# A change to a kernel

A Trainium2 kernel in raw Bass. Each change is traced through the code before it is run; then its result is given, and at the end why.

## The inputs

From the reference program:

~~~python
kernel_name = 'mk_macaron_d1_jaxref_r8_7b8864'
_drawn_inputs = setup_inputs
def setup_inputs(seed: int=0):
    np.random.seed(seed)
    _w = jnp.asarray
    def _L0_attn_setup():
        import jax, jax.numpy as jnp
        import numpy as np
        B, S, E, H, G = (2, 256, 256, 16, 4)
        D = E // H
        key = jax.random.key(seed)
        ks = jax.random.split(key, 7)
        scale = 1.0 / np.sqrt(E)
        x = jax.random.normal(ks[0], (B, S, E), dtype=jnp.float32)
        Wq = jax.random.normal(ks[1], (H, E, D), dtype=jnp.float32) * scale
        bq = jax.random.normal(ks[2], (H, D), dtype=jnp.float32) * 0.02
        Wk = jax.random.normal(ks[3], (G, E, D), dtype=jnp.float32) * scale
        bk = jax.random.normal(ks[4], (G, D), dtype=jnp.float32) * 0.02
        Wv = jax.random.normal(ks[5], (G, E, D), dtype=jnp.float32) * scale
        bv = jax.random.normal(ks[6], (G, D), dtype=jnp.float32) * 0.02
        return {'x': x, 'Wq': Wq, 'bq': bq, 'Wk': Wk, 'bk': bk, 'Wv': Wv, 'bv': bv}
    _L0_attn_in = _L0_attn_setup()
    def _L0_ffn_setup():
        import jax, jax.numpy as jnp
        import numpy as np
        H, I, E = (256, 512, 8)
        B, S = (2, 256)
        key = jax.random.key(seed)
        ks = jax.random.split(key, 5)
        scale = 0.02
        return {'hidden_states': jax.random.normal(ks[0], (B, S, H), dtype=jnp.float32), 'router_w': jax.random.normal(ks[1], (H, E), dtype=jnp.float32) * scale, 'gate_w': jax.random.normal(ks[2], (E, H, I), dtype=jnp.float32) * scale, 'up_w': jax.random.normal(ks[3], (E, H, I), dtype=jnp.float32) * scale, 'down_w': jax.random.normal(ks[4], (E, I, H), dtype=jnp.float32) * scale}
    _L0_ffn_in = _L0_ffn_setup()
    _d = {'L0_attn_x': _L0_attn_in['x'], 'L0_attn_Wq': _L0_attn_in['Wq'], 'L0_attn_bq': _L0_attn_in['bq'], 'L0_attn_Wk': _L0_attn_in['Wk'], 'L0_attn_bk': _L0_attn_in['bk'], 'L0_attn_Wv': _L0_attn_in['Wv'], 'L0_attn_bv': _L0_attn_in['bv'], 'L0_ffn_router_w': _L0_ffn_in['router_w'], 'L0_ffn_gate_w': _L0_ffn_in['gate_w'], 'L0_ffn_up_w': _L0_ffn_in['up_w'], 'L0_ffn_down_w': _L0_ffn_in['down_w']}
    _x0 = _d['L0_attn_x']
    _d['L0_attn_x'] = jax.random.normal(jax.random.fold_in(jax.random.key(seed), 1), (8, 256, 256), dtype=_x0.dtype)
    del _x0
    return _d
def setup_inputs(seed=0):
    import zlib
    import numpy as np
    out = dict(_drawn_inputs(seed))
    spreads = {}
    factors = {'L0_attn_bq': 8.0,
     'L0_attn_bk': 8.0,
     'L0_ffn_router_w': 4.376,
     'L0_ffn_gate_w': 4.08,
     'L0_ffn_up_w': 4.045,
     'L0_ffn_down_w': 4.043}
    for name, (base, spread) in spreads.items():
        noise = np.random.default_rng([zlib.crc32(name.encode()), seed]).standard_normal(out[name].shape)
        drawn = base * np.exp(spread * noise) if base else spread * noise
        out[name] = jnp.asarray(drawn.astype(out[name].dtype))
    for name, factor in factors.items():
        out[name] = (out[name] * factor).astype(out[name].dtype)
    return out
~~~

## The kernel

This version passes the check below. Parts that the changes do not touch are left out, as marked.

~~~python
from contextlib import ExitStack
import concourse.bass as bass
import numpy as np
from concourse import mybir
F32 = mybir.dt.float32
BF16 = mybir.dt.bfloat16
I32 = mybir.dt.int32
ALU = mybir.AluOpType
ACT = mybir.ActivationFunctionType
AX = mybir.AxisListType
P = 128
B, S, H = 8, 256, 256
T = B * S
NT = T // P
C = H // P
TB = S // P
NE, I = 8, 512
IC = I // P
BA = 5
TA = TB * BA
NO = 14
SUB = 32
NQ = P // SUB
NP = 2 * NE + 1
MIX = 15
NSB = NE + NO
NS = 2 * NE + NO
WE = 3 * C * I
NH, NG, D = 16, 4, 16
HG = NH // NG
PAD = 2 * T
EPS = 1e-5
RSQRT_MAGIC = float(0x5F3759DF)
NEG = -1e30
Q_PART = (0, 0, 0, 2, 1, 1)
K_PART = (2, 1, 0, 0, 0, 1)
KROWS = len(Q_PART) * D
EARLY = 3
WARM = 10
WARM_ARM = 8
WARM_REST = 6
DOUBLE = 5
FIRST_HALF = 2 * NG
AHEAD = NG + 3
SCORES = 3 * NG + 3
WARM_FRONT = 7
WARM_WAIT = 12
PHASE_TILES = ((0, TA), (TA, NT))
NV = 11
XG, OB, QB, VB = NE, 4, 3, 4
FIRST_B = (5, 6)
FIRST = 5
STAGE = 8
SLOTS = 4
LOGIT_BANK = (3, 0, 0)
LOGIT_ROUNDS = ((0, 4), (4, 5), (5, 8))
SIDE = (0, 2)
FINAL = B - 1
NQV = 4
QW = 64
NQB = S // QW
LATE = NH // 4 * B - 7
CONST = {"ident": P, "desc": NE, "lower": NE * NE, "srow": NSB, "base": NE, "end": NE, "over": NE, "prow": 1, "pick": 2 * P // 4}
CONST_AT = dict(zip(CONST, np.cumsum([0] + list(CONST.values())[:-1]).tolist()))
CONST_N = sum(CONST.values())
CONSTB = {"identb": P, "before": P, "ones": P, "iota": P, "toks": NT * 2, "mask": HG * P}
CONSTB_AT = dict(zip(CONSTB, np.cumsum([0] + list(CONSTB.values())[:-1]).tolist()))
CONSTB_N = sum(CONSTB.values())
def split_partitions(a, n):
    (row, p), *cols = a.ap
    return bass.AP(a.tensor, a.offset, [[row * (p // n), n], [row, p // n], [1, int(np.prod([c for _, c in cols]))]])
def chunk(n):
    if n < FIRST_HALF:
        return divmod(n, 2)
    if n < 3 * NG:
        return n - FIRST_HALF, 2
    return divmod(n, 3)
def chunks(n, u):
    at = 3 * (n + AHEAD) + u
    return range(at, at + 1) if at < 3 * NG * B else ()
def tile_of(p):
    return p if p < MIX or p >= NP else 2 * NE if p == MIX else p - 1
def mixed(p):
    return p == MIX or p >= NP
def mixed_before(p):
    return (p > MIX) + max(p - NP, 0)
def constants():
    p = np.arange(P)
    f = np.zeros((P, CONST_N), np.float32)
    b = np.zeros((P, CONSTB_N), np.float32)
    def put(a, at, name, v):
        v = np.asarray(v, np.float32).reshape(-1, np.asarray(v).shape[-1])
        a[:, at[name]:at[name] + v.shape[1]] = v
    put(f, CONST_AT, "ident", np.eye(P))
    put(f, CONST_AT, "desc", NE - np.arange(NE)[None])
    put(f, CONST_AT, "lower", (np.arange(NE)[None, :] < np.arange(NE)[:, None]).reshape(1, -1))
    put(f, CONST_AT, "srow", np.arange(NSB)[None])
    put(f, CONST_AT, "base", P * np.arange(NE)[None])
    put(f, CONST_AT, "end", P * (np.arange(NE)[None] + 1))
    put(f, CONST_AT, "over", P * (NE - 1 - np.arange(NE)[None]))
    put(f, CONST_AT, "prow", p[:, None])
    col = np.arange(2 * P // 4)
    put(f, CONST_AT, "pick", (p[:, None] % P // 32 % TB == col[None] // NE % TB) &
        (p[:, None] % 32 // NE == col[None] // (TB * NE)) & (p[:, None] % NE == col[None] % NE))
    toks = np.zeros((P, NT, 2))
    toks[:, :, 0] = P * np.arange(NT)[None] - PAD
    toks[:, :, 1] = p[:, None]
    put(b, CONSTB_AT, "toks", toks.reshape(P, -1))
    put(b, CONSTB_AT, "identb", np.eye(P))
    put(b, CONSTB_AT, "before", p[:, None] < p[None, :])
    put(b, CONSTB_AT, "ones", np.ones((1, P)))
    put(b, CONSTB_AT, "iota", p[None, :])
    half = np.arange(QW)
    put(b, CONSTB_AT, "mask", np.tile(np.where(half[None, :] > half[:, None], NEG, 0.0), (P // QW, HG * P // QW)))
    return f, b
def macaron(nc, x, wq, bq, wkv, bk, bv, router, wall, constf, constb, onerow,
            out):
    with ExitStack() as ctx:
        def sb(name, shape, dt=F32):
            return ctx.enter_context(nc.sbuf_tensor(name, shape, dt))
        def sem(name):
            return ctx.enter_context(nc.semaphore(name))
        def dram(name, shape, dt=F32):
            return nc.dram_tensor(name, shape, dt).ap()
        rows = dram("rows", (T, H))
        x2d = dram("x2d", (T, H))
        ffn_out = [x2d, out]
        W = sb("W", [P, NE * WE])
        xnrT = sb("xnrT", [P, C, S])
        wr = sb("wr", [P, C, NE])
        wrc = sb("wrc", [P, C, NE])
        wq_s = sb("wq_s", [P, C, NH * D])
        wkv_s = sb("wkv_s", [P, C, 2 * NG * D])
        bq_s = sb("bq_s", [P, 2])
        bk_s = sb("bk_s", [NG * D, 1])
        bv_s = sb("bv_s", [P, NG * D])
        cf = sb("cf", [P, CONST_N])
        cb = sb("cb", [P, CONSTB_N], BF16)
        bn = sb("bn", [P, NT, 6])
        mv = sb("mv", [P, NT, 2])
        ve = sb("ve", [P, NT])
        hv = sb("hv", [P, NT], I32)
        rs = sb("rs", [P, NT], I32)
        nw = sb("nw", [P, NT])
        lg = sb("lg", [P, NT, NE])
        sg = sb("sg", [P, NT, NE])
        pay = sb("pay", [P, NT, 3])
        eq = sb("eq", [P, NT, NE])
        pm = sb("pm", [P, NT])
        oh = sb("oh", [P, NT, NE], BF16)
        pr = sb("pr", [P, NT, 3])
        vals = sb("vals", [P, NT, NV], BF16)
        rk = sb("rk", [P, NT, NE])
        rg = sb("rg", [P, NT, NE])
        pa = sb("pa", [P, TA], BF16)
        pos = sb("pos", [P, NT])
        gone = sb("gone", [P, TA])
        na = sb("na", [P, 2, NE])
        rem = sb("rem", [P, 2, NE])
        no = sb("no", [P, NE], I32)
        lw = sb("lw", [P, NE, NE])
        bt = sb("bt", [P, 9, NE])
        tl = sb("tl", [P, NE], I32)
        eq4 = sb("eq4", [P, NQ, NE])
        ef4 = sb("ef4", [P, 2, NQ])
        widx = sb("widx", [P, NQ], I32)
        eg = sb("eg", [1, NO - 1, NE])
        ef = sb("ef", [1, 2, NO - 1])
        eoff = sb("eoff", [1, NO], I32)
        ip = sb("ip", [P, 3, NT], I32)
        jt = sb("jt", [P, NT])
        rb = sb("rb", [P, NT], BF16)
        J = sb("J", [P, NT, NSB], BF16)
        R1 = sb("R1", [P, NT, P], BF16)
        JV = sb("JV", [P, 2 * 3 * S], BF16)
        V1 = JV[:, 0:TA * NV * NE].rearrange("p (t k e) -> p t k e", t=TA, k=NV)
        sl = sb("sl", [P, NV, NSB])
        tf = sb("tf", [P, NSB])
        sidx = sb("sidx", [P, NS], I32)
        gidx = sb("gidx", [P, NS], I32)
        ms = sb("ms", [P, 3, NS])
        half = QB * NH * S // 2
        full = QB * (NH + NG) * S // 2
        shapes = (("xt", (NT, H)), ("q32", (NQB, 2, QW)), ("qr", (NQB, 2, QW)), ("qp", (2, 3, S)), ("xn", (2, TB, H)),
                  ("xnT", (2, C, S)), ("PT", (2, 3 * 512)))
        area = sb("area", [P, full + sum(int(np.prod(d)) for _, d in shapes)])
        views, at_ = {}, full
        for name, d in shapes:
            n = int(np.prod(d))
            names = "abc"[:len(d)]
            views[name] = area[:, at_:at_ + n].rearrange(f"p ({' '.join(names)}) -> p {' '.join(names)}",
                                                         **dict(zip(names, d)))
            at_ += n
        xt, q32, qr, xn, xnT, PT = (views[name] for name in ("xt", "q32", "qr", "xn", "xnT", "PT"))
        PTf = PT.rearrange("p a b -> p (a b)")
        qp = views["qp"].rearrange("p a b c -> p (a b c)").bitcast(BF16).rearrange(
            "p (r k i m q) -> p r k i m q", r=2, k=3, i=NQB, m=2)
        stage = area[:, half:half + NQ * WE].rearrange("p (q n) -> p q n", q=NQ)
        avg = area[:, 0:P]
        zeros = PTf[:, 4 * I:5 * I]
        def part(at, *shape):
            n = int(np.prod(shape))
            names = "abc"[:len(shape)]
            v = area[:, at:at + n]
            if len(shape) > 1:
                v = v.rearrange(f"p ({' '.join(names)}) -> p {' '.join(names)}",
                                **dict(zip(names, shape)))
            return v, at + n
        xT, used = part(0, 2, C, P)
        xs, used = part(used, 2, H)
        sil, used = part(used, 2, I)
        hT, used = part(used, 2, IC, P)
        ob, used = part(used, OB, H)
        xg, used = part((QB - 1) * NH * S // 2, XG, H)
        k32 = sb("k32", [NG * D, S])
        kr = sb("kr", [NG * D, S])
        vT = sb("vT", [P, S])
        kp = JV[0:NG * D, 0:2 * 3 * S].rearrange("p (r k s) -> p r k s", r=2, k=3)
        Qs = area[:, 0:half].bitcast(BF16).rearrange("p (r h i n) -> p r h i n", r=QB, h=NH // 2, i=NQB)
        Ks = area[:, half:full].bitcast(BF16).rearrange("p (r h s) -> p r h s", r=QB, h=NG)
        V = sb("V", [P, VB, TB, NG, 2 * D])
        mxa = sb("mxa", [P, 2, NH // 2, NQB])
        nmx = sb("nmx", [P, NH // 2, NQB], BF16)
        mT = sb("mT", [NH // 2 * NQB, P], BF16)
        fin = sb("fin", [1, 2])
        hh = PTf[:, 4 * I:6 * I].rearrange("p (r i) -> p r i", r=2)
        J1 = PTf[:, 0:NT * NV * NSB // 2].bitcast(BF16).rearrange("p (t k j) -> p t k j", t=NT, k=NV)
        OT = sb("OT", [P, 2, S])
        wide = xnrT[:].rearrange("p c s -> p (c s)")[:, 0:C * SLOTS * 32].rearrange("p (c q n) -> p c q n", c=C, q=SLOTS)
        turned = OT
        own = xnrT
        rc = sb("rc", [P, TB, HG])
        at = sb("at", [P, TB, HG * D])
        bank = [ctx.enter_context(nc.psum_tensor(f"bank{i}", [P, 512], F32)) for i in range(8)]
        bankm = bank[6][:, 0:P].bitcast(BF16)
        def cst(name):
            return cf[:, CONST_AT[name]:CONST_AT[name] + CONST[name]]
        def cstb(name):
            return cb[:, CONSTB_AT[name]:CONSTB_AT[name] + CONSTB[name]]
        ident, identb = cst("ident"), cstb("identb")
        rsf = rs[:].bitcast(F32)
        s_x = [sem(f"s_x{b}") for b in range(B)]
        s_cf = sem("s_cf")
        s_wr = sem("s_wr")
        s_cb = sem("s_cb")
        s_zero = sem("s_zero")
        s_lt = sem("s_lt")
        s_lc = sem("s_lc")
# ... lines 249 to 261 left out
        s_rowb = sem("s_rowb")
        s_ls = sem("s_ls")
        s_sg = [sem(f"s_sg{l}") for l in range(2)]
        s_pace = sem("s_pace")
# ... lines 266 to 324 left out
        LN_GROUPS = (((0, BA), (BA, B)), ((0, 1), (1, 2), (2, 5)))
        def tiles(k, i):
            b0, b1 = LN_GROUPS[k][i]
            return TB * b0, TB * b1
        def ln_sums(k, t, seen):
            if t % TB == 0:
                nc.vector.wait_ge(s_x[t // TB], 16 * (k + 1))
            nc.vector.bn_stats(bn[:, t, :], xt[:, t, :]).then_inc(dve, 1)
            seen[0] += 1
# ... lines 334 to 345 left out
        def link(ins, seen):
            seen[0] += 1
            ins.then_inc(dve, 1)
            nc.vector.wait_ge(dve, seen[0])
        def mark(ins, seen):
            seen[0] += 1
            ins.then_inc(dve, 1)
        def plink(ins, seen):
            seen[0] += 1
            ins.then_inc(pool, 1)
            nc.gpsimd.wait_ge(pool, seen[0])
# ... lines 357 to 385 left out
        def ln_newton(k, i, seen, eng=nc.gpsimd):
            t0, t1 = tiles(k, i)
            v, r, n = ve[:, t0:t1], rsf[:, t0:t1], nw[:, t0:t1]
            eng.wait_ge(s_st[k], i + 1)
            if eng is nc.gpsimd:
                newton(v, r, n, s_rs[k], seen)
                return
            newton_dve(v, r, n, s_rs[k], seen)
        def of_round(a, b):
            a = a.rearrange("p (b t) -> p b t", t=TB)
            lo, hi = max(b - 1, 0), b + 5
            if b == FINAL:
                return a[:, B - 2:B]
            if b == 0:
                return a[:, hi:hi + 1]
            return a[:, lo:hi + 1:hi - lo] if hi < B else a[:, lo:lo + 1]
        def round_tiles(b):
            if b == FINAL:
                return range(TB * (B - 2), NT)
            return ([TB * (b - 1) + i for i in range(TB)] if b >= 1 else []) + \
                   ([TB * (b + 5) + i for i in range(TB)] if b + 5 < B else [])
        def round_stats_next(b, seen):
            nc.vector.wait_ge(s_x[b + 5], 32)
            for t in range(TB * (b + 5), TB * (b + 6)):
                mark(nc.vector.bn_stats(bn[:, t, :], xt[:, t, :]), seen)
        def round_stats_done(b, seen):
            nc.vector.wait_ge(a_x3, NG * B if b == FINAL else NG * b)
            for t in range(TB * (b - 1), NT if b == FINAL else TB * b):
                mark(nc.vector.bn_stats(bn[:, t, :], xt[:, t, :]), seen)
        def round_aggr(b, seen):
            nc.vector.wait_ge(dve, seen[0])
            for t in round_tiles(b):
                mark(nc.vector.bn_aggr(mv[:, t, :], bn[:, t, :]), seen)
        def round_eps(b, seen):
            nc.vector.wait_ge(dve, seen[0])
            mark(nc.vector.tensor_scalar(of_round(ve[:], b), of_round(mv[:, :, 1], b), EPS, None, ALU.add), seen)
        def round_half(b, seen):
            nc.vector.wait_ge(dve, seen[0])
            mark(nc.vector.tensor_scalar(of_round(hv[:], b), of_round(ve[:].bitcast(I32), b), 1, None,
                                         ALU.arith_shift_right), seen)
        def round_guess(b, seen):
            nc.vector.wait_ge(dve, seen[0])
            nc.vector.tensor_scalar(of_round(rs[:], b), of_round(hv[:], b), -1.0, RSQRT_MAGIC,
                                    ALU.mult, ALU.add).then_inc(s_st[2], 1)
        def round_last(seen):
            round_stats(FINAL, seen)
            round_newton(FINAL, seen)
        def round_newton(b, seen, *part):
            eng, steps = (nc.vector, newton_dve) if b == FINAL else (nc.gpsimd, newton)
            eng.wait_ge(s_st[2], b + 1)
            steps(of_round(ve[:], b), of_round(rsf, b), of_round(nw[:], b), s_rs[2], seen, *part)
        def round_stats(b, seen):
            round_stats_done(b, seen)
            round_aggr(b, seen)
            round_eps(b, seen)
            round_half(b, seen)
            round_guess(b, seen)
# ... lines 443 to 452 left out
        def ln_transpose(k, b, ps):
            if k == 0:
                nc.tensor.wait_ge(s_x[b], 16)
            elif k == 1:
                nc.tensor.wait_ge(s_xn, TB * (b + 1))
            else:
                nc.tensor.wait_ge(a_x3, NG * (b + 1))
            src = xn[:, b % 2] if k == 1 else xt[:, TB * b:TB * b + TB]
            o = ps[:].rearrange("p (c s) -> p c s", c=C)
            for i in range(TB):
                for c in range(C):
                    last = nc.tensor.transpose(o[:, c, i * P:(i + 1) * P],
                                               src[:, i, c * P:(c + 1) * P], ident)
            last.then_inc(s_xp[k], 1)
        def ln_evacuate(k, b, ps):
            nc.scalar.wait_ge(s_xp[k], b + 1)
            dst = xnT[:, b % 2] if k < 2 else xnrT[:]
            nc.scalar.copy(dst, ps[:].rearrange("p (c s) -> p c s", c=C)).then_inc(s_xs[k], 1)
        def centre_pe():
            pe = nc.tensor
            pe.wait_ge(s_wr, 16)
            pe.wait_ge(s_zero, 2)
            for c in range(C):
                last = pe.matmul(bank[5][:, 0:NE], avg, wr[:, c, :], start=(c == 0), stop=(c == C - 1))
            last.then_inc(s_wc, 1)
        def centre_dve():
            v = nc.vector
            v.wait_ge(s_wc, 1)
            v.tensor_tensor(wrc[:], wr[:], bank[5][:, 0:NE].unsqueeze(1).to_broadcast([P, C, NE]),
                            ALU.subtract).then_inc(s_wc, 1)
            v.wait_ge(s_wc, 2)
            v.wait_ge(s_const, 1)
            v.tensor_copy(wide[:, :, 0, 0:NE], wrc[:]).then_inc(s_wc, 1)
        def spread_router(p):
            p.wait_ge(s_wc, 3)
            for q in range(1, SLOTS):
                p.tensor_copy(wide[:, :, q, NE * q:NE * q + NE], wrc[:]).then_inc(s_wc, 1)
        def round_of(b):
            return next(i for i, (b0, b1) in enumerate(LOGIT_ROUNDS) if b0 <= b < b1)
# ... lines 492 to 509 left out
        def logits_turn(i):
            a = nc.scalar
            a.wait_ge(s_lt, LOGIT_ROUNDS[i][1])
            if i == 2:
                a.wait_ge(s_lp[0], 1)
            a.copy(turned[:, i % 2, 0:P], bank[LOGIT_BANK[i]][:, 0:P]).then_inc(s_lc, 1)
        def logits_pick(i):
            pe = nc.tensor
            b0, b1 = LOGIT_ROUNDS[i]
            pe.wait_ge(s_lc, i + 1)
            n = TB * NE
            pe.matmul(bank[4 if i < 2 else 3][:, n * b0:n * b1], turned[:, i % 2, 0:P], cst("pick")[:, 0:n * (b1 - b0)],
                      start=True, stop=True).then_inc(s_lp[0], 1)
        def logits(b, ps):
            pe = nc.tensor
            pe.wait_ge(s_xs[2], b + 1)
            for i in range(TB):
                for c in range(C):
                    last = pe.matmul(ps[:, i * NE:(i + 1) * NE], xnrT[:, c, i * P:(i + 1) * P],
                                     wrc[:, c, :], start=(c == 0), stop=(c == C - 1))
            last.then_inc(s_lp[1], 1)
        def logits_copy(b, ps):
            a = nc.scalar
            a.wait_ge(s_lp[1], b + 1)
            a.copy(lg[:, TB * b:TB * b + TB], ps[:, 0:TB * NE].rearrange("p (t e) -> p t e", e=NE)).then_inc(s_ls, 1)
        def route_scale(l, phase):
            v = nc.vector
# ... lines 537 to 541 left out
            else:
                v.wait_ge(s_ls, t1 // TB)
                v.wait_ge(s_rs[2], (t1 // TB + 1, FINAL + 1)[phase])
                raw = lg[:, t0:t1]
            v.tensor_tensor(sg[:, t0:t1], raw, rsf[:, t0:t1].unsqueeze(2).to_broadcast([P, t1 - t0, NE]),
                            ALU.mult).then_inc(s_sg[l], 1)
        def route_exp(l, phase):
            a = nc.scalar
            t0, t1 = PHASE_TILES[phase]
            a.wait_ge(s_sg[l], phase + 1)
            a.activation(sg[:, t0:t1], sg[:, t0:t1], ACT.Exp, scale=-1.0).then_inc(s_ex[l], 1)
        def rows_written(eng, phase):
            if phase == 0:
                eng.wait_ge(s_rowa, 16 * BA)
            else:
                eng.wait_ge(s_rowb, 16 * (B - BA))
        def write_rows(eng, b):
            eng.wait_ge(a_x3, NG * (b + 1))
            eng.dma_start(rows[S * b:S * b + S, :].rearrange("(t p) f -> p t f", p=P),
                          xt[:, TB * b:TB * b + TB, :]).then_inc(s_rowa if b < BA else s_rowb, 16)
# ... lines 562 to 587 left out
        def first_values(l, seen):
            v = nc.vector
            v.wait_ge(dve, seen[0])
            v.wait_ge(s_oh[l], 1)
            v.tensor_tensor(V1, oh[:, 0:TA].unsqueeze(2).to_broadcast([P, TA, NV, NE]),
                            vals[:, 0:TA].unsqueeze(3).to_broadcast([P, TA, NV, NE]), ALU.mult).then_inc(s_ja[l], 1)
# ... lines 594 to 658 left out
            def by_expert(a):
                return a.unsqueeze(1).to_broadcast([P, NT, NE])
# ... lines 661 to 686 left out
        def rest_values(l, quarters):
            v = nc.vector
            v.wait_ge(s_jj[l], 1)
            h = NT // NQV
            for t in (h * i for i in quarters):
                v.tensor_tensor(J1[:, t:t + h], J[:, t:t + h].unsqueeze(2).to_broadcast([P, h, NV, NSB]),
                                vals[:, t:t + h].unsqueeze(3).to_broadcast([P, h, NV, NSB]),
                                ALU.mult).then_inc(s_jb[l], 1)
        def rest_experts(l, seen):
# ... lines 696 to 707 left out
            v.tensor_copy(eoff[:, n:n + 1], bt[0:1, 4, NE - 1:NE]).then_inc(s_us[l], 1)
        def warm(n=WARM, ps=bank[3]):
            for i in range(n):
                nc.tensor.matmul(ps[:], identb, cstb("mask"), start=True, stop=True)
        def first_ranks_pe(l, ranks, counts):
            pe = nc.tensor
            pe.wait_ge(s_oh[l], 1)
            first_counts_pe(counts)
            n = TA * NE
            o2 = oh[:].rearrange("p t e -> p (t e)")[:, 0:n]
            pe.matmul(ranks[:, 0:n], cstb("before"), o2, start=True, stop=False)
            for s in range(1, TA):
                last = pe.matmul(ranks[:, s * NE:n], cstb("ones"), o2[:, 0:n - s * NE],
                                 start=False, stop=(s == TA - 1))
            last.then_inc(s_ra[l], 1)
        def first_counts_pe(ps):
            for t in range(TA):
                nc.tensor.matmul(ps[:, NV * NE:NV * NE + NE], cstb("ones"), oh[:, t, :],
                                 start=(t == 0), stop=(t == TA - 1))
        def first_slots_pe(l, ps):
            pe = nc.tensor
            for t in range(TA):
                if t == 0:
                    pe.wait_ge(s_ja[l], 2)
                if t == TA // 2:
                    pe.wait_ge(s_ja[l], 3)
                last = pe.matmul(ps[:, 0:NV * NE], R1[:, t, :], V1[:, t].rearrange("p k e -> p (k e)"),
                                 start=(t == 0), stop=(t == TA - 1))
            last.then_inc(s_sa[l], 1)
# ... lines 737 to 749 left out
        def rest_slots_pe(l, ps):
            pe = nc.tensor
            for t in range(NT):
                if t % (NT // NQV) == 0:
                    pe.wait_ge(s_jb[l], 3 + t // (NT // NQV))
                last = pe.matmul(ps[:, 0:NV * NSB], R1[:, t, :], J1[:, t].rearrange("p k j -> p (k j)"),
                                 start=(t == 0), stop=(t == NT - 1))
            last.then_inc(s_sb[l], 1)
        def tiles_over(eng, l):
            eng.wait_ge(s_us[l], 3)
            return eng.value_load(eoff[0:1, NO - 1:NO], min_val=0, max_val=NO - 1)
        def gather_from(table, dst, j, done):
            nc.gpsimd.indirect_dma_start(
                dst, None, table, bass.IndirectOffsetOnAxis(ap=gidx[:, bass.ds(j, 1)], axis=0)).then_inc(done, 16)
        def gather(l, j):
            table = (x, rows)[l]
            if l == 1 and j < NE:
                table = rows[0:TA * P]
            gather_from(table, xg[:, j % XG, :], tile_of(j), f_g[l][j % XG])
        def scatter(l, j):
            t = tile_of(j)
            nc.gpsimd.indirect_dma_start(
                ffn_out[l], bass.IndirectOffsetOnAxis(ap=sidx[:, bass.ds(t, 1)], axis=0),
                ob[:, j % OB, :], None, bounds_check=T - 1, oob_is_err=False).then_inc(f_s[l][j % OB], 16)
        def load_group(q):
            nc.gpsimd.indirect_dma_start(
                stage[:, q, :], None, wall, bass.IndirectOffsetOnAxis(ap=widx[:, q:q + 1], axis=0)).then_inc(s_sw, 16)
        def scattered(l, n):
            p = nc.gpsimd
            for j in range(n - OB, n):
                p.wait_ge(f_s[l][j % OB], 16 * (j // OB + 1))
            if n < 2 * NE + NO:
                p.wait_ge(f_g[l][n % XG], 16 * (n // XG + 1))
# ... lines 783 to 819 left out
        def zero_rows(p):
            p.memset(zeros, 0.0).then_inc(s_const, 1)
            p.wait_ge(s_const, 4)
            p.wait_ge(s_x[B - 1], 16)
            p.dma_start(x2d[0:S, :].rearrange("(t p) f -> p t f", p=P),
                        zeros.rearrange("p (t f) -> p t f", t=TB)).then_inc(s_zd, 16)
# ... lines 826 to 860 left out
        def weights_at(k):
            return nc.tensor.value_load(eoff[0:1, bass.ds(k, 1)], min_val=0, max_val=(NE - 1) * WE)
# ... lines 863 to 905 left out
        def down_sum(n):
            return bank[7 if n >= DOUBLE and n % 2 else 6][:, 0:H]
# ... lines 908 to 947 left out
        def closing_pe(l, j, off):
            if mixed(j - 1):
                ffn_transpose_hidden(l, j - 1)
            ffn_down(l, j - 1, off)
            if l == 0:
                rest_pe(j - 2, True)
                rest_pe(j - 1, False)
        def ffn_pe(l):
            pe = nc.tensor
            offs = [(tile_of(j) % NE) * WE for j in range(NP)]
            for j in range(NP):
                if j == 0:
                    ffn_transpose(l, 0)
                    if l == 0:
                        warm(2, bank[2])
                    else:
                        ln_transpose(2, B - 1, bank[4])
                if l == 0 and j < NE:
                    pe.wait_ge(s_w[j], 48)
                    pe.nop().then_inc(s_pace, 1)
                if j == MIX:
                    pe.wait_ge(s_sw, 16 * NQ * (l + 1))
                if j == MIX + 1:
                    ffn_transpose_hidden(l, MIX)
                ffn_gate_up(l, j, offs[j])
                if j + 1 < NP:
                    ffn_transpose(l, j + 1)
                if j == SIDE[l] + 4:
                    rest_slots_pe(l, bank[4])
                if l == 1 and j == 0:
                    logits(B - 1, bank[7])
                if j == SIDE[l]:
                    rest_ranks_pe(l, bank[7])
                if j >= 1:
                    ffn_down(l, j - 1, offs[j - 1])
                if j == MIX - 2:
                    used = tiles_over(pe, l)
            further_pe(l, NP, used, offs[NP - 1])
        def ffn_act(l):
            a = nc.scalar
            def copy_tile(n):
                a.wait_ge(f_xp[l], n + 1)
                if n >= 2:
                    a.wait_ge(f_up[l], n - 1)
                a.copy(xT[:, n % 2], bank[5][:, 0:H].rearrange("p (c s) -> p c s", c=C)).then_inc(f_xs[l], 1)
            def copy_hidden(n):
                a.wait_ge(f_hp[l], mixed_before(n) + 1)
                a.wait_ge(f_y[l], n - 1)
                a.copy(hT[:, n % 2], bank[4][:].rearrange("p (i s) -> p i s", i=IC)).then_inc(f_hs[l], 1)
            def gate(n):
                a.wait_ge(f_gp[l], n + 1)
                if n >= 2:
                    a.wait_ge(f_h[l], n - 1)
                a.activation(sil[:, n % 2, :], bank[n % 2][:], ACT.Silu).then_inc(f_si[l], 1)
# ... lines 1002 to 1120 left out
        def a_proj_kv(b, ps=bank[6]):
            for c in range(C):
                last = nc.tensor.matmul(ps[:, 0:S], wkv_s[:, c, :], xnT[:, b % 2, c, :],
                                        start=(c == 0), stop=(c == C - 1))
            last.then_inc(a_kv, 1)
        def a_vt_act(b, ps=bank[6]):
            a = nc.scalar
            a.wait_ge(a_kv, b + 1)
            if b >= 1:
                a.wait_ge(a_vp, b)
            a.copy(vT[NG * D:P], ps[NG * D:P, 0:S]).then_inc(a_vt, 1)
        def a_vt_pe(b, ps=bank[6]):
            nc.tensor.wait_ge(a_vt, b + 1)
            nc.tensor.wait_ge(a_k32, b + 1)
            for i in range(TB):
                last = nc.tensor.transpose(ps[:, S + i * NG * D:S + (i + 1) * NG * D],
                                           vT[NG * D:P, i * P:(i + 1) * P], ident[NG * D:P, NG * D:P])
            last.then_inc(a_vp, 1)
# ... lines 1139 to 1147 left out
        def a_split_act2(b):
            a_high_q(b)
            a_high_k(b)
        def a_high_q(b):
            a = nc.scalar
            if b >= 2:
                a.wait_ge(a_qs[(b - 2) % QB], stacks_written(b - 2))
            a.wait_ge(a_q32, b + 1)
            a.copy(qp[:, b % 2, 0], q32[:]).then_inc(a_qh, 1)
        def a_high_k(b):
            a = nc.scalar
            a.wait_ge(a_k32, b + 1)
            a.copy(kp[:, b % 2, 0], k32[:]).then_inc(a_qh, 1)
        def a_split_act3(b):
            a = nc.scalar
            a.wait_ge(a_qr, 2 * b + 1)
            a.copy(qp[:, b % 2, 1], qr[:]).then_inc(a_qm, 1)
            a.wait_ge(a_qr, 2 * b + 2)
            a.copy(kp[:, b % 2, 1], kr[:]).then_inc(a_qm, 1)
        def a_split_dve(b, ps=bank[6]):
            a_split_k(b, ps)
            a_split_v(b, ps)
        def a_split_k(b, ps=bank[6]):
            v = nc.vector
            v.wait_ge(a_kv, b + 1)
            if b >= 1:
                v.wait_ge(a_qr, 2 * b)
            v.tensor_scalar(k32[:], ps[0:NG * D, 0:S], bk_s[:], None, ALU.add).then_inc(a_k32, 1)
        def a_keys_act(b, ps):
            a = nc.scalar
            a.wait_ge(a_kv, b + 1)
            a.wait_ge(a_qr, 2 * b)
            a.activation(k32[:], ps[0:NG * D, 0:S], ACT.Identity, bias=bk_s[:]).then_inc(a_k32, 1)
        def a_split_v(b, ps=bank[6]):
            v = nc.vector
            v.wait_ge(a_vp, b + 1)
            v.tensor_tensor(V[:, b % VB, :, :, 0:D],
                            ps[:, S:S + TB * NG * D].rearrange("p (t g d) -> p t g d", t=TB, g=NG),
                            bv_s[:].rearrange("p (g d) -> p g d", g=NG).unsqueeze(1).to_broadcast([P, TB, NG, D]),
                            ALU.add).then_inc(a_v, 1)
        def a_split_dve2(b, v=nc.vector):
            a_rest_q(b, v)
            a_rest_k(b, v)
        def a_rest_q(b, v=nc.vector):
            v.wait_ge(a_qh, 2 * b + 1)
            if b >= 1:
                v.wait_ge(a_ql, 2 * b)
            v.tensor_tensor(qr[:], q32[:], qp[:, b % 2, 0], ALU.subtract).then_inc(a_qr, 1)
        def a_rest_k(b, v=nc.vector):
            v.wait_ge(a_qh, 2 * b + 2)
            v.tensor_tensor(kr[:], k32[:], kp[:, b % 2, 0], ALU.subtract).then_inc(a_qr, 1)
        def a_split_dve3(b, v=nc.vector):
            v.wait_ge(a_qm, 2 * b + 1)
            v.tensor_tensor(qp[:, b % 2, 2], qr[:], qp[:, b % 2, 1], ALU.subtract).then_inc(a_ql, 1)
            v.wait_ge(a_qm, 2 * b + 2)
            v.tensor_tensor(kp[:, b % 2, 2], kr[:], kp[:, b % 2, 1], ALU.subtract).then_inc(a_ql, 1)
# ... lines 1204 to 1211 left out
        def a_first_q(eng, part, half):
            i0 = NQB // 2 * (1 - half)
            eng.wait_ge((a_qh, a_qm, a_ql)[part], 1)
            third = qp[:, 0, part, i0:i0 + NQB // 2].rearrange("p i m q -> p (i m q)")
            for k in [k for k, q in enumerate(Q_PART) if q == part]:
                eng.dma_start(Qs[k * D:k * D + D, 0, :, i0:i0 + NQB // 2].rearrange("d h i n -> d h (i n)"),
                              third).then_inc((a_qa, a_qs[0])[half], 16)
        def a_stack_k(eng, b, part):
            r = b % QB
            eng.wait_ge((a_qh, a_qm, a_ql)[part], 2 * b + 2)
            third = kp[:, b % 2, part]
            for k in [k for k, q in enumerate(K_PART) if q == part]:
                eng.dma_start(Ks[k * D:k * D + D, r].rearrange("d g s -> d (g s)"), third).then_inc(
                    a_qs[r] if b else a_qa, 16)
        def a_stack(sp, b):
            for part in range(3):
                a_stack_q(sp, b, part)
                a_stack_k(sp, b, part)
        def stacks_written(b):
            n = 16 * (len(Q_PART) + len(K_PART))
            return n * (b // QB) + (16 * len(Q_PART) if b % QB == 0 else n)
        def a_max_row(sp, b):
            r = b % QB
            sp.wait_ge(a_ms, b + 1)
            sp.dma_start(Qs[KROWS:KROWS + 1, r].rearrange("o h i n -> o (h i n)"), mT[:]).then_inc(a_mq[r], 16)
# ... lines 1237 to 1268 left out
        def a_neg_dve(b):
            v = nc.vector
            v.wait_ge(a_am, 3 * NG * (b + 1))
            if b >= 1:
                v.wait_ge(a_mp, b)
            v.tensor_scalar(nmx[:], mxa[:, b % 2], -1.0, None, ALU.mult).then_inc(a_nm, 1)
        def a_neg_pe(b):
            pe = nc.tensor
            pe.wait_ge(a_nm, b + 1)
            pe.transpose(bankm[0:NH // 2 * NQB, 0:P], nmx[:].rearrange("p h i -> p (h i)"), identb).then_inc(a_mp, 1)
        def a_neg_copy(b):
            v = nc.vector
            v.wait_ge(a_mp, b + 1)
            if b >= 1:
                v.wait_ge(a_mq[(b - 1) % QB], 16 * ((b - 1) // QB + 1))
            v.tensor_copy(mT[:], bankm[0:NH // 2 * NQB, 0:P]).then_inc(a_ms, 1)
        def a_scores(n, u):
            pe = nc.tensor
            b, g = divmod(n, NG)
            r = b % QB
            if g == 0 and u == 0:
                pe.wait_ge(a_mq[r], 16 * (b // QB + 1))
            if n >= 1:
                pe.wait_ge(a_e, 3 * (n - 1) + u + 1)
            i0, k0 = ((0, 0), (2, 0), (2, P))[u]
            for h in range(2):
                o = bank[u][:, h * S:(h + 1) * S].rearrange("p (m i q) -> p i m q", m=2, i=2)
                last = pe.matmul(o, Ks[0:KROWS + 1, r, g, k0:k0 + P],
                                 Qs[0:KROWS + 1, r, 2 * g + h, i0:i0 + 2].rearrange("p i (m q) -> p i m q", m=2),
                                 start=True, stop=True)
            last.then_inc(a_st, 1)
        def a_exp(n, u):
            a = nc.scalar
            a.wait_ge(a_st, 3 * n + u + 1)
            if u == 0 and n >= 2:
                a.wait_ge(a_o, n - 1)
            a.activation(PT[:, n % 2, u * 512:(u + 1) * 512], bank[u][:], ACT.Exp,
                         scale=D ** -0.5).then_inc(a_e, 1)
        def a_mask(n):
            p = nc.gpsimd
            for u in (0, 2):
                src = PT[:, n % 2, 512 * u:512 * u + 512].rearrange("p (h q) -> p h q", h=HG)
                p.wait_ge(a_e, 3 * n + u + 1)
                p.affine_select(out=src, in_=src, compare_op=ALU.is_ge, fill=0.0, base=0,
                                pattern=[[0, HG], [1, P]], channel_multiplier=-1).then_inc(a_pm, 1)
        def a_values(n):
            pe = nc.tensor
            b, g = divmod(n, NG)
            pe.wait_ge(a_pm, 2 * n + 2)
            pe.wait_ge(a_v, b + 1)
            if n >= 1:
                pe.wait_ge(a_os, n)
            c0 = (n % 2) * S
            early = PT[:, n % 2, 0:1024].rearrange("p (u h q) -> p h u q", u=2, h=HG)
            for h in range(HG):
                pe.matmul(bank[5][32 * h:32 * h + 32, c0:c0 + S].rearrange("p (u q) -> p u q", u=2),
                          V[:, b % VB, 0, g, :], early[:, h], start=True, stop=False, tile_position=(0, 32 * h))
            for h in range(HG):
                last = pe.matmul(bank[5][32 * h:32 * h + 32, c0 + P:c0 + S], V[:, b % VB, 1, g, :],
                                 PT[:, n % 2, 1024 + h * P:1024 + (h + 1) * P], start=False, stop=True,
                                 tile_position=(0, 32 * h))
            last.then_inc(a_o, 1)
        def a_values_copy(n):
            a = nc.scalar
            a.wait_ge(a_o, n + 1)
            if n >= 2:
                a.wait_ge(a_ot, n - 1)
            a.copy(OT[:, n % 2, :], bank[5][:, (n % 2) * S:(n % 2) * S + S]).then_inc(a_os, 1)
        def heads_bank(n):
            return bank[3] if n >= LATE and n % 2 else bank[7]
        def a_heads_pe(n):
            pe = nc.tensor
            pe.wait_ge(a_os, n + 1)
            if n > LATE:
                pe.wait_ge(a_x3, n - 1)
            elif n == LATE:
                pe.wait_ge(a_am, 3 * NG * B)
            elif n >= 1:
                pe.wait_ge(a_x3, n)
            for i in range(TB):
                last = pe.transpose(heads_bank(n)[:, i * P:(i + 1) * P], OT[:, n % 2, i * P:(i + 1) * P], ident)
            last.then_inc(a_ot, 1)
        def heads(n):
            return heads_bank(n)[:, 0:S].rearrange("p (t h d) -> p t h d", t=TB, h=HG)
        def a_heads_sum(n, seen):
            nc.vector.wait_ge(a_ot, n + 1)
            mark(nc.vector.reciprocal(rc[:], heads(n)[:, :, :, D]), seen)
        def a_heads_div(n, seen):
            nc.vector.wait_ge(dve, seen[0])
            mark(nc.vector.tensor_tensor(at[:].rearrange("p t (h d) -> p t h d", h=HG), heads(n)[:, :, :, 0:D],
                                         rc[:].unsqueeze(3).to_broadcast([P, TB, HG, D]), ALU.mult), seen)
        def a_heads_add(n, seen):
            b, g = divmod(n, NG)
            nc.vector.wait_ge(dve, seen[0])
            xs = xt[:, TB * b:TB * b + TB, HG * D * g:HG * D * (g + 1)]
            nc.vector.tensor_tensor(xs, xs, at[:], ALU.add).then_inc(a_x3, 1)
        def owners(n):
            v = nc.vector
            t = tile_of(n)
            tok = tf[:, t - NE:t - NE + 1]
            v.tensor_scalar(own[:, n % 2, 0:P], cstb("iota"), tok, None, ALU.is_equal)
            v.tensor_scalar(own[:, n % 2, P:S], cstb("iota"), float(P), tok, ALU.add, ALU.is_equal).then_inc(s_own, 1)
        def rest_pe(n, first):
            pe = nc.tensor
            pe.wait_ge(s_own, n - (NP - 2) + 1)
            pe.wait_ge(f_o[0], n + 1)
            for i in range(TB):
                last = pe.matmul(bank[0][:, i * H:(i + 1) * H], own[:, n % 2, i * P:(i + 1) * P], ob[:, n % OB, :],
                                 start=first and i == 0, stop=not first and i == TB - 1)
            if not first:
                last.then_inc(s_rest, 1)
        def rest_dve(seen):
            v = nc.vector
            v.wait_ge(s_x[0], 32)
            v.wait_ge(s_rest, 1)
            first = xt[:, 0:TB, :]
            link(v.tensor_tensor(first, first, bank[0][:].rearrange("p (t f) -> p t f", t=TB), ALU.add), seen)
        def attention_pe():
            pe = nc.tensor
            warm(WARM_ARM)
            pe.wait_ge(s_st[1], 1)
            warm(WARM_REST)
            pe.wait_ge(s_aw, 16 * 5)
            ln_transpose(1, 0, PRO_T[0])
            a_proj_q(0, PRO_Q[0])
            a_proj_kv(0, PRO_KV[0])
            warm(WARM_REST)
            pe.wait_ge(a_qr, 2)
            warm(WARM_REST)
            ln_transpose(1, 1, PRO_T[1])
            a_vt_pe(0, PRO_KV[0])
            warm(2)
            a_proj_q(1, PRO_Q[1])
            a_proj_kv(1, PRO_KV[1])
            pe.wait_ge(s_one, 16)
            for n in range(3 * AHEAD):
                a_max_pe(n)
                if n == 0:
                    a_vt_pe(1, PRO_KV[1])
                if n == 3:
                    ln_transpose(1, 2, PRO_T[2])
                if n == 5:
                    pe.wait_ge(a_q32, 1)
                    a_proj_q(2, PRO_Q[2], (0,))
                if n == 7:
                    a_proj_q(2, PRO_Q[2], (1,))
                if n == 9:
                    pe.wait_ge(a_v, 1)
                    pe.wait_ge(a_k32, 1)
                    a_proj_kv(2, PRO_KV[2])
                if 3 * NG - 2 <= n < SCORES:
                    warm(2, bank[0])
                if n == 3 * NG - 1:
                    a_neg_pe(0)
                if n == 3 * NG + 1:
                    a_vt_pe(2, PRO_KV[2])
                    pe.wait_ge(a_q32, 3)
                    ln_transpose(1, 3, PRO_T[3])
                if n == SCORES:
                    warm(3, bank[0])
                    pe.wait_ge(a_v, 3)
                    for i in range(3):
                        a_scores(0, i)
            for n in range(NG * B):
                b, g = divmod(n, NG)
                if n + 1 < NG * B:
                    a_scores(n + 1, 0)
                for c in chunks(n, 0):
                    a_max_pe(c)
                if n + 1 < NG * B:
                    a_scores(n + 1, 1)
                if g == 1 and b + 3 < B:
                    a_vt_pe(b + 3)
                if g == 2 and b >= 1:
                    pe.wait_ge(a_ms, min(b + 2, B))
                    if b >= 2:
                        pe.wait_ge(s_ls, b - 1)
                    ln_transpose(2, b - 1, bank[6])
                if g == 3 and b >= 1:
                    logits(b - 1, bank[6])
                for c in chunks(n, 1):
                    a_max_pe(c)
                if n + 1 < NG * B:
                    a_scores(n + 1, 2)
                if g == 1:
                    if b >= 2:
                        pe.wait_ge(s_ls, b - 1)
                    pe.wait_ge(a_v, min(b + 4, B))
                    if b + 1 < B:
                        a_neg_pe(b + 1)
                a_values(n)
                for c in chunks(n, 2):
                    a_max_pe(c)
                if g == 0 and b + 3 < B:
                    if n >= 2:
                        pe.wait_ge(a_x3, n - 1)
                    a_proj_q(b + 3)
                    a_proj_kv(b + 3)
                if g == 0 and b == B - 3:
                    pe.wait_ge(s_ls, b - 1)
                    warm(5, bank[6])
                if n == LATE + 2:
                    first_ranks_pe(1, bank[4], bank[4][:, P:])
                if n == LATE + 4:
                    first_slots_pe(1, bank[4][:, P:])
                if n >= 1:
                    pe.wait_ge(a_q32, min(b + 4, B))
                    a_heads_pe(n - 1)
                if g == 3 and b + 4 < B:
                    pe.wait_ge(a_ms, b + 2)
                    if b >= 1:
                        pe.wait_ge(s_ls, b)
                    ln_transpose(1, b + 4, bank[6])
            a_heads_pe(NG * B - 1)
            pe.wait_ge(s_ls, B - 1)
            ffn_pe(1)
        PRO_T = (bank[6], bank[0], bank[6], bank[7])
        PRO_Q = ((bank[7], bank[4]), (bank[1], bank[1]), (bank[7], bank[7]))
        PRO_KV = (bank[5], bank[2], bank[5])
        @block.sync
        def _(sp):
            for b in range(B):
                sp.dma_start(xt[:, TB * b:TB * b + TB, :],
                             x[S * b:S * b + S, :].rearrange("(t p) f -> p t f", p=P)).then_inc(s_x[b], 16)
            def load_expert(e):
                n = WE // 3
                for m in range(3):
                    sp.dma_start(W[:, e * WE + m * n:e * WE + (m + 1) * n],
                                 wall[e * P:(e + 1) * P, m * n:(m + 1) * n]).then_inc(s_w[e], 16)
            for e in range(EARLY):
                load_expert(e)
            for e in range(EARLY, NE):
                sp.wait_ge(s_pace, e - EARLY + 1)
                load_expert(e)
            for dst, src in ((wq_s[:], wq.rearrange("(c p) e -> p c e", p=P)),
                             (wkv_s[:], wkv.rearrange("(c p) e -> p c e", p=P)),
                             (bq_s[:], bq), (bk_s[:], bk), (bv_s[:], bv)):
                sp.dma_start(dst, src).then_inc(s_aw, 16)
            sp.wait_ge(s_most, 1)
            sp.wait_ge(f_up[0], MIX + 1)
            for b in range(B):
                if b == 1:
                    sp.wait_ge(s_fin[0], 1)
                sp.dma_start(xt[:, TB * b:TB * b + TB, :],
                             x2d[S * b:S * b + S, :].rearrange("(t p) f -> p t f", p=P)).then_inc(s_x[b], 16)
            sp.dma_start(Ks[KROWS:KROWS + 1].rearrange("o r g s -> o (r g s)"), onerow).then_inc(s_one, 16)
            a_first_q(sp, 0, 0)
            a_first_q(sp, 1, 0)
            a_first_q(sp, 2, 0)
            a_stack_k(sp, 0, 2)
            a_first_q(sp, 0, 1)
            a_first_q(sp, 1, 1)
            a_first_q(sp, 2, 1)
            a_stack_q(sp, 1, 0)
            a_stack_q(sp, 1, 1)
            a_stack_k(sp, 1, 1)
            a_stack_q(sp, 1, 2)
            a_stack_k(sp, 1, 2)
            a_max_row(sp, 0)
            a_stack_q(sp, 2, 0)
            a_stack_k(sp, 2, 0)
            a_stack_q(sp, 2, 1)
            a_stack_k(sp, 2, 1)
            a_stack_q(sp, 2, 2)
            a_stack_k(sp, 2, 2)
            for b in range(B):
                if b + 1 < B:
                    a_max_row(sp, b + 1)
                if b + 3 < B:
                    a_stack(sp, b + 3)
        @block.gpsimd
        def _(p):
            seen = [0]
            p.memset(wide, 0.0).then_inc(s_const, 1)
            nc.gpsimd.memset(V[:], 0.0).then_inc(s_const, 1)
            p.wait_ge(s_const, 2)
            nc.gpsimd.memset(V[:, :, :, :, D:D + 1], 1.0).then_inc(s_const, 1)
            p.wait_ge(s_const, 3)
            spread_router(p)
            zero_rows(p)
            ffn_pool(0, seen)
            ln_newton(1, 1, seen)
            ln_newton(1, 2, seen)
            a_split_dve2(1, p)
            a_split_dve3(1, p)
            a_split_dve2(2, p)
            a_split_dve3(2, p)
            a_mask(0)
            for n in range(NG * B):
                if n + 1 < NG * B:
                    a_mask(n + 1)
                b, g = divmod(n, NG)
                if g < TB and b + 4 < B:
                    ln_apply(b + 4, p, (g,))
                if g == 2 and b + 3 < B:
                    a_split_dve3(b + 3, p)
                if g == 3 and b < B - 3:
                    round_newton(b, seen)
                if n == LATE - 2:
                    round_newton(B - 3, seen, (0, 1))
                if n == LATE - 1:
                    round_newton(B - 3, seen, (2,))
                if LATE + 2 <= n < LATE + 5:
                    round_newton(B - 2, seen, (n - LATE - 2,))
            ffn_pool(1, seen)
        @block.scalar
        def _(a):
            a.dma_start(cf[:], constf).then_inc(s_cf, 16)
            a.dma_start(wr[:], router.rearrange("(c p) e -> p c e", p=P)).then_inc(s_wr, 16)
            a.dma_start(cb[:], constb).then_inc(s_cb, 16)
            for b in range(B):
                if b >= 2:
                    a.wait_ge(s_lt, b - 1)
                ln_evacuate(0, b, bank[6 + b % 2])
                if b == BA - 1:
                    logits_turn(0)
                if b == BA:
                    logits_turn(1)
                    route_exp(0, 0)
            logits_turn(2)
            route_exp(0, 1)
            ffn_act(0)
            ln_evacuate(1, 0, PRO_T[0])
            a_split_act(0, PRO_Q[0])
            a_high_q(0)
            a_vt_act(0, PRO_KV[0])
            a_high_k(0)
            a_split_act3(0)
            a_stack_k(a, 0, 0)
            a_stack_k(a, 0, 1)
            ln_evacuate(1, 1, PRO_T[1])
            a_split_act(1, PRO_Q[1])
            a_vt_act(1, PRO_KV[1])
            a_high_q(1)
            a_high_k(1)
            ln_evacuate(1, 2, PRO_T[2])
            a_split_act3(1)
            a_stack_k(a, 1, 0)
            a_split_act(2, PRO_Q[2])
            a_keys_act(2, PRO_KV[2])
            a_high_q(2)
            a_high_k(2)
            a_vt_act(2, PRO_KV[2])
            a_split_act3(2)
            ln_evacuate(1, 3, PRO_T[3])
            for u in range(3):
                a_exp(0, u)
            for n in range(NG * B):
                b, g = divmod(n, NG)
                more = n + 1 < NG * B
                prep = b + 3 < B
                if more:
                    a_exp(n + 1, 0)
                if prep and g == 1:
                    a_split_act2(b + 3)
                if prep and g == 2:
                    a_split_act3(b + 3)
                if more:
                    a_exp(n + 1, 1)
                    a_exp(n + 1, 2)
                if g == 2 and b >= 1:
                    ln_evacuate(2, b - 1, bank[6])
                    write_rows(a, b - 1)
                a_values_copy(n)
                if prep and g == 0:
                    a_split_act(b + 3)
                    a_vt_act(b + 3)
                if g == 3 and b >= 1:
                    logits_copy(b - 1, bank[6])
                if n == LATE:
                    route_exp(1, 0)
                if g == 3 and b + 4 < B:
                    ln_evacuate(1, b + 4, bank[6])
            write_rows(a, B - 1)
            ffn_act(1)
        @block.vector
        def _(v):
            seen = [0]
            v.memset(R1[:, 0:4, :], 0.0).then_inc(s_zero, 1)
            v.memset(avg, 1.0 / H).then_inc(s_zero, 1)
            for t in range(*tiles(0, 0)):
                ln_sums(0, t, seen)
                if t == 1:
                    centre_dve()
            ln_stats(0, 0, seen)
            ln_newton(0, 0, seen, v)
            route_scale(0, 0)
            t0, t1 = tiles(0, 1)
            ln_sums(0, t0, seen)
            v.wait_ge(s_cb, 16)
            route_choice(0, 0, seen)
            first_values(0, seen)
            first_ranks(0, seen, bank[5])
            ln_sums(0, t0 + 1, seen)
            slots(0, 0, seen, bank[1])
            for t in range(t0 + 2, t1):
                ln_sums(0, t, seen)
            ln_stats(0, 1, seen)
            normalise(0, 0)
            ln_newton(0, 1, seen, v)
            normalise(0, 1)
            route_scale(0, 1)
            route_choice(0, 1, seen)
            ffn_dve(0, seen)
            rest_dve(seen)
            for t in range(*tiles(1, 0)):
                ln_sums(1, t, seen)
            ln_stats(1, 0, seen)
            ln_newton(1, 0, seen, v)
            ln_apply(0)
            for t in range(*tiles(1, 1)):
                ln_sums(1, t, seen)
            ln_stats(1, 1, seen)
            t0, t1 = tiles(1, 2)
            for t in range(t0, t1 - TB):
                ln_sums(1, t, seen)
# ... lines 1685 to 1761 left out
        def _(pe):
# ... lines 1763 to 1784 left out
            logits_first(B - 1)
            warm(WARM_WAIT // 2, bank[2])
            logits_pick(2)
            warm(WARM_WAIT // 2, bank[2])
            ffn_pe(0)
def kernel(**inputs):
# ... lines 1791 to 1812 left out
    args = [nc.dram_tensor(n, v.shape, mybir.dt.from_np(v.dtype), kind="ExternalInput").ap()
            for n, v in arrays.items()]
    out = nc.dram_tensor("out", (T, H), F32, kind="ExternalOutput").ap()
# ... lines 1816 to 1819 left out
~~~

## The check

Each version is built for the chip and then run in the instruction-level simulator with its race detector on. The run must end, and the outputs must be finite and agree with the reference within bounds. A version can fail by a data race, a semaphore race, a deadlock, NaN or inf, wrong values, a read of memory that it has not written, or a refusal by the build. The simulator fills memory that was never written with NaN and refuses most reads of bytes that still belong to an earlier tile.

## Change 1, to the kernel above

~~~diff
--- before.py
+++ after.py
@@ -45,6 +45,8 @@
 SCORES = 3 * NG + 3
 WARM_FRONT = 7
 WARM_WAIT = 12
+WARM_RANKS = 4
+WARM_LAST = 9
 PHASE_TILES = ((0, TA), (TA, NT))
 NV = 11
 XG, OB, QB, VB = NE, 4, 3, 4
@@ -1468,6 +1470,8 @@
                     pe.wait_ge(s_ls, b - 1)
                     warm(5, bank[6])
                 if n == LATE + 2:
+                    pe.wait_ge(s_ls, B - 1)
+                    warm(WARM_RANKS, bank[6])
                     first_ranks_pe(1, bank[4], bank[4][:, P:])
                 if n == LATE + 4:
                     first_slots_pe(1, bank[4][:, P:])
@@ -1481,6 +1485,7 @@
                     ln_transpose(1, b + 4, bank[6])
             a_heads_pe(NG * B - 1)
             pe.wait_ge(s_ls, B - 1)
+            warm(WARM_LAST, bank[2])
             ffn_pe(1)
         PRO_T = (bank[6], bank[0], bank[6], bank[7])
         PRO_Q = ((bank[7], bank[4]), (bank[1], bank[1]), (bank[7], bank[7]))
~~~

### Trace

1. The diff, hunk by hunk.
 - Constants: `WARM_RANKS = 4` and `WARM_LAST = 9`. No memory is touched.
 - `attention_pe`, inside the `n` loop under `if n == LATE + 2:`: a new `pe.wait_ge(s_ls, B - 1)` and `warm(WARM_RANKS, bank[6])`, both before `first_ranks_pe(1, bank[4], bank[4][:, P:])`. These touch semaphore s_ls and PSUM bank 6.
 - After the loop: `warm(WARM_LAST, bank[2])` between the existing `pe.wait_ge(s_ls, B - 1)` and `ffn_pe(1)`. This touches PSUM bank 2.

2. Numbers. B = 8, NG = 4 and NH = 16, so `LATE = NH // 4 * B - 7` = 32 - 7 = 25. The new wait sits at n = 27, where `divmod(27, 4)` gives b = 6, g = 3. Its threshold is B - 1 = 7. The loop runs n = 0..31.

3. Legality of the new matmuls. `warm` issues `matmul(ps[:], identb, cstb("mask"), start=True, stop=True)`. The mask has HG * P = 4 * 128 = 512 columns, and a bank is [P, 512] F32, so each matmul fills exactly one bank. Both operands are bf16 constants in `cb`, loaded long before and already used by earlier `warm` calls. Nothing is wrong here.

4. Who raises s_ls? The printed increment is in `logits_copy(b, ps)`: `a.wait_ge(s_lp[1], b + 1)`, then the copy with `.then_inc(s_ls, 1)`. s_lp[1] is raised only by `logits`, through `last.then_inc(s_lp[1], 1)`. One call of `logits` on the tensor queue therefore allows one step of s_ls.

5. Trips of `logits` in `attention_pe`: `if g == 3 and b >= 1: logits(b - 1, bank[6])`.
 - First, n = 7: logits(0), and s_ls can reach 1.
 - Middle, n = 19 (b = 4): logits(3), and s_ls can reach 4.
 - n = 27 (b = 6): logits(5), and s_ls can reach 6. This call stands above the new wait in the same iteration.
 - Last, n = 31 (b = 7): logits(6), and s_ls can reach 7.
 The eighth call, `logits(B - 1, bank[7])`, is in `ffn_pe(1)`, after the loop.

6. The scalar side agrees. `if g == 3 and b >= 1: logits_copy(b - 1, bank[6])` runs logits_copy(5) at n = 27, for the sixth increment, and logits_copy(6) at n = 31, for the seventh.

7. Can s_ls be 7 when the tensor queue stands at the new wait? At that point six `logits` calls have been issued, so s_lp[1] is at most 6. `logits_copy(6)` requires `s_lp[1]` >= 7, which only the call at n = 31 can supply, and that call is behind the wait on the same tensor stream. The wait needs an event that its own stream issues four iterations later. TensorE's reorder window does not help: the Trainium skill's TensorE page says only LDWEIGHTS is pulled ahead, with MATMULs kept in program order.

8. Could an unprinted line add to s_ls? The passing code's other waits fix the count. At n = 30 (b = 7, g = 2), `pe.wait_ge(s_ls, b - 1)` asks for 6 before bank 6 is reused, and after the loop `pe.wait_ge(s_ls, B - 1)` asks for 7 after seven calls. `route_scale` on phase 0 waits for `t1 // TB` = 10 // 2 = 5. All match one increment per batch. An extra hidden increment would break the meaning of these guards, and none is printed.

9. Neighbours of the wait. The scalar engine can go on only until it needs later scores: `a_exp(29, 0)` at its n = 28 needs `a_scores(29, 0)`, which the tensor queue issues at n = 28. So ACT stops there, before logits_copy(6), and the other engines starve in turn. Nothing outside the cycle frees it.

10. Bank 6 at n = 27, apart from the wait: the pending reader is logits_copy(5), and a count of 6 would have covered it. The demanded 7 protects it too, but is never reached.

11. Bank 2 after the loop: would `warm(WARM_LAST, bank[2])` clobber scores not yet read? The last are `a_scores(31, 2)`, read by `a_exp(31, 2)`. `a_values(31)` waits `a_pm` >= 64, and `a_mask(31)` waits `a_e` >= 96, so that read is done before the warm matmuls. `ffn_gate_up` is left out; its use of bank 2 follows on the same queue.

12. Weighing. The finding of step 7 holds on every schedule: the tensor queue at n = 27 waits for s_ls = 7, while at most 6 can arrive until n = 31. The bank accesses raise no earlier fault. The forecast is a deadlock in the attention, after the first FFN has run normally.

Verdict before the run: it deadlocks (chance of passing: 2 in 100).

### Result

The version deadlocked.

~~~text
DeadlockException: Deadlock detected!
simulate(): machine quiescent with 58 timeline(s) still parked — deadlock:
  core 0 I-1226: parked on SemWait { wait: SyncWait { sync_type: semaphore, id: 243, ant_name: Some("a_e"), wait_mode: sem_ge_imm, wait_value: Some(88), wait_reg: None }, receive_overhead_ns: 35 }
  core 0 I-14728: parked on SemWait { wait: SyncWait { sync_type: semaphore, id: 97, ant_name: Some("barrier_Pool_Activation_PE_DVE_SP_release"), wait_mode: sem_ge_imm, wait_value: Some(1), wait_reg: None }, receive_overhead_ns: 0 }
  core 0 I-2458: parked on SemWait { wait: SyncWait { sync_type: semaphore, id: 242, ant_name: Some("a_st"), wait_mode: sem_ge_imm, wait_value: Some(88), wait_reg: None }, receive_overhead_ns: 4 }
  core 0 I-4320: parked on SemWait { wait: SyncWait { sync_type: semaphore, id: 247, ant_name: Some("a_ot"), wait_mode: sem_ge_imm, wait_value: Some(27), wait_reg: None }, receive_overhead_ns: 7 }
[cut]
~~~

## Trying a fix

Step 7 found it. a_st at 88 is `a_exp(29, 0)`, a_e at 88 is `a_mask(29)` and a_ot at 27 is `a_heads_sum(26)`, all starved by step 7's wait; its own s_ls line is not in the message, which is cut. The repair must ask only for batch 5's copy, count b = 6.

~~~diff
--- before.py
+++ after.py
@@ -1471,5 +1471,5 @@
                     warm(5, bank[6])
                 if n == LATE + 2:
-                    pe.wait_ge(s_ls, B - 1)
+                    pe.wait_ge(s_ls, b)
                     warm(WARM_RANKS, bank[6])
                     first_ranks_pe(1, bank[4], bank[4][:, P:])
~~~

At n = 27 the sixth `logits`, `a_scores(28, 2)` and `a_values(27)` stand before the wait, so the scalar queue can reach `logits_copy(5)` and raise s_ls to 6. That frees bank 6 for the warm matmuls, and the seventh increment needs a later `logits`, so it is ordered after the wait. The remaining risk is bank 2 after the loop, where the last reader is covered through a_pm, and the left-out vector code. Chance of passing: 93 in 100.

The patched version passed the check.

The run confirms that a count of 6 lets the tensor queue pass n = 27, and that the kernel ends with correct values; the patched version was not run on a chip. The patch cures the fault: the wait stays and still holds the warm matmuls off `bank[6]` until logits_copy(5) has read it. It gives up only the tensor queue's freedom to run ahead of that copy. No other printed place needs mending.

## Why change 1 failed

A wait can be met only by increments whose causes do not stand behind it on its own queue. That follows from the code and in-order issue on the tensor queue. Before the change the wait for B - 1 stood only after the loop, behind logits(6). The Trainium skill's page on hangs names unsatisfiable semaphore waits as a cause, so a chip would hang as well; not run.

The trace in hindsight. Step 7 decided it. The result bears out step 9's account of the other engines. Step 8 went beyond the printed increments and rested on consistency between waits; the deadlock and the pass at a count of 6 fit it. Step 10 already held the threshold that the patched version uses. Step 11, on `bank[2]`, left `ffn_gate_up` open because it is left out; `warm(WARM_LAST, bank[2])` stays in the patched version, which passed. The trace named no second fault, and the run showed none.

To carry over. When a wait is copied from after a loop to inside it, count the increments that can arrive at that iteration without anything that stands behind the wait on its own queue; the threshold must not exceed them.
